# A change to a kernel

A Trainium2 kernel in Tile for eight cores. Each change is traced through the code before it is run; then its result is given, and at the end why.

## The inputs

From the reference program:

~~~python
kernel_name = 'mk_prb_d1_jaxref_r4_a31bfd'
_drawn_inputs = setup_float32
def setup_float32(seed: int=0):
    np.random.seed(seed)
    _w = jnp.asarray
    def _L0_attn_setup():
        import jax, jax.numpy as jnp
        import numpy as np
        import math
        B, L, D_MODEL = (2, 512, 256)
        NUM_HEADS = 16
        FEATURE_DIM = 16
        HEAD_DIM = D_MODEL // NUM_HEADS
        EPS = 1e-12
        def taylor_exp(x):
            d = x.shape[-1]
            r2 = math.sqrt(2.0)
            rd = math.sqrt(d)
            rrd = math.sqrt(rd)
            x2 = (x[..., :, None] * x[..., None, :]).reshape(*x.shape[:-1], d * d) / r2
            ones = jnp.ones_like(x[..., :1])
            return jnp.concatenate([ones, x / rrd, x2 / rd], axis=-1)
        key = jax.random.key(0)
        k0, k1, k2, k3, k4 = jax.random.split(key, 5)
        hidden_states = jax.random.normal(k0, (B, L, D_MODEL), dtype=jnp.float32)
        s = 1.0 / math.sqrt(D_MODEL)
        Wq = jax.random.normal(k1, (FEATURE_DIM * NUM_HEADS, D_MODEL), dtype=jnp.float32) * s
        Wk = jax.random.normal(k2, (FEATURE_DIM * NUM_HEADS, D_MODEL), dtype=jnp.float32) * s
        Wv = jax.random.normal(k3, (NUM_HEADS * HEAD_DIM, D_MODEL), dtype=jnp.float32) * s
        Wo = jax.random.normal(k4, (D_MODEL, NUM_HEADS * HEAD_DIM), dtype=jnp.float32) * s
        return {'hidden_states': hidden_states, 'Wq': Wq, 'Wk': Wk, 'Wv': Wv, 'Wo': Wo}
    _L0_attn_in = _L0_attn_setup()
    def _L0_ffn_setup():
        import jax, jax.numpy as jnp
        import numpy as np
        E = 8
        TOP_K = 2
        DIM = 256
        HID = 512
        key = jax.random.key(0)
        k1, k2, k3, k4, k5 = jax.random.split(key, 5)
        s = 0.02
        x = jax.random.normal(k1, (2, 512, DIM), dtype=jnp.float32)
        Wg = jax.random.normal(k2, (DIM, E), dtype=jnp.float32) * s
        W1 = jax.random.normal(k3, (E, DIM, HID), dtype=jnp.float32) * s
        W2 = jax.random.normal(k4, (E, DIM, HID), dtype=jnp.float32) * s
        W3 = jax.random.normal(k5, (E, HID, DIM), dtype=jnp.float32) * s
        return {'x': x, 'Wg': Wg, 'W1': W1, 'W2': W2, 'W3': W3}
    _L0_ffn_in = _L0_ffn_setup()
    _d = {'L0_attn_hidden_states': _L0_attn_in['hidden_states'], 'L0_attn_Wq': _L0_attn_in['Wq'], 'L0_attn_Wk': _L0_attn_in['Wk'], 'L0_attn_Wv': _L0_attn_in['Wv'], 'L0_attn_Wo': _L0_attn_in['Wo'], 'L0_ffn_Wg': _L0_ffn_in['Wg'], 'L0_ffn_W1': _L0_ffn_in['W1'], 'L0_ffn_W2': _L0_ffn_in['W2'], 'L0_ffn_W3': _L0_ffn_in['W3']}
    _x0 = _d['L0_attn_hidden_states']
    _d['L0_attn_hidden_states'] = jax.random.normal(jax.random.fold_in(jax.random.key(0), 1), (8, 512, 256), dtype=_x0.dtype)
    del _x0
    return _d
def setup_float32(seed=0):
    import zlib
    import numpy as np
    out = dict(_drawn_inputs(seed))
    spreads = {}
    factors = {'L0_ffn_Wg': 3.884, 'L0_ffn_W1': 3.387, 'L0_ffn_W2': 3.356, 'L0_ffn_W3': 3.354}
    for name, (base, spread) in spreads.items():
        noise = np.random.default_rng([zlib.crc32(name.encode()), seed]).standard_normal(out[name].shape)
        drawn = base * np.exp(spread * noise) if base else spread * noise
        out[name] = jnp.asarray(drawn.astype(out[name].dtype))
    for name, factor in factors.items():
        out[name] = (out[name] * factor).astype(out[name].dtype)
    return out
def setup_inputs():
    return {k: jnp.asarray(v).astype(jnp.bfloat16) for k, v in setup_float32(0).items()}
~~~

## The kernel

This version passes the check below. Lines that stand in the diff are not repeated here, as marked.

~~~python
import concourse.bass as bass
import concourse.tile as tile
from concourse import mybir
from concourse.libnrt import PhysicalAddress, get_dma_mask_from_physical, logical_to_physical_core_id
F32 = mybir.dt.float32
BF16 = mybir.dt.bfloat16
U32 = mybir.dt.uint32
AF = mybir.ActivationFunctionType
OP = mybir.AluOpType
# ... lines 10 to 15 stand in the diff
def kernel(tc: tile.TileContext, ins: dict, outs: list) -> None:
    nc = tc.nc
    x_d = ins["L0_attn_hidden_states"]
    out_d = outs[0]
    from contextlib import ExitStack
    with ExitStack() as st:
        cst = st.enter_context(tc.sbuf_pool(name="cst", bufs=1))
        wk = st.enter_context(tc.sbuf_pool(name="wk", bufs=3))
        psp = st.enter_context(tc.psum_pool(name="psp", bufs=7))
        accp = st.enter_context(tc.psum_pool(name="accp", bufs=1))
        drp = st.enter_context(tc.tile_pool(name="drp", bufs=1, space=bass.MemoryType.DRAM))
        def bank(shape, dt, name):
            return psp.tile(shape, dt, name=name, tag="ps")
        x_sb = cst.tile([128, NT, D], BF16, name="x_sb")
        xv = x_d[0].rearrange("(j p) c -> p j c", p=128)
        nc.sync.dma_start(out=x_sb[:, 0:2], in_=xv[:, 0:2])
        nc.sync.dma_start(out=x_sb[:, 2:4], in_=xv[:, 2:4])
        wraw = {}
        def load_w(eng, n):
            wraw[n] = cst.tile([128, 2, D], BF16, name=f"raw_{n}")
            eng.dma_start(out=wraw[n][:], in_=ins[f"L0_attn_{n}"][:, :].rearrange("(k p) c -> p k c", p=128))
        load_w(nc.sync, "Wq")
        load_w(nc.sync, "Wk")
        wg_sb = cst.tile([128, 2, E], BF16, name="wg_sb")
        nc.sync.dma_start(out=wg_sb[:], in_=ins["L0_ffn_Wg"][:, :].rearrange("(k p) e -> p k e", p=128))
        load_w(nc.sync, "Wv")
        w1 = cst.tile([128, E, 2, HID], BF16, name="W1")
        w2 = cst.tile([128, E, 2, HID], BF16, name="W2")
        w3 = cst.tile([128, E, 4, D], BF16, name="W3")
        def load_expert(e):
            for t, n in ((w1, "W1"), (w2, "W2"), (w3, "W3")):
                nc.sync.dma_start(out=t[:, e], in_=ins[f"L0_ffn_{n}"][e].rearrange("(k p) f -> p k f", p=128))
        for e in range(E):
            load_expert(e)
            if e == 0:
                load_w(nc.sync, "Wo")
        tiny = cst.tile([128, 1], F32, name="tiny")
        nc.vector.memset(tiny[:], 0.0)
        nc.scalar.activation(out=tiny[:], in_=tiny[:], func=AF.Silu)
        warm = cst.tile([128, 512], BF16, name="warm")
        nc.vector.memset(warm[:], 0.0)
        def keep_warm(n, rhs):
            wps = bank([128, 512], F32, "wps")
            for _ in range(n):
                nc.tensor.matmul(wps[:, :rhs.shape[-1]], lhsT=warm[:, :128], rhs=rhs, start=True, stop=True)
        ident = cst.tile([128, 128], BF16, name="ident")
        nc.gpsimd.memset(ident[:], 0.0)
        nc.gpsimd.affine_select(out=ident[:], in_=ident[:], compare_op=OP.not_equal, fill=1.0, base=0,
                                pattern=[[-1, 128]], channel_multiplier=1)
        nhalf = cst.tile([128, NT], F32, name="nhalf")
        nc.vector.memset(nhalf[:], -0.5)
        ones = cst.tile([128, 128], BF16, name="ones")
        nc.vector.memset(ones[:], 1.0)
        par_i = cst.tile([128, 2], mybir.dt.int32, name="par_i")
        nc.gpsimd.iota(par_i[:], pattern=[[16, 2]], base=0, channel_multiplier=1)
        par_j = cst.tile([128, 2], mybir.dt.int32, name="par_j")
        nc.vector.tensor_scalar(out=par_j[:], in0=par_i[:], scalar1=4, scalar2=1,
                                op0=OP.logical_shift_right, op1=OP.bitwise_and)
        par = cst.tile([128, 2], F32, name="par")
        nc.vector.tensor_scalar(out=par[:], in0=par_j[:], scalar1=-0.25, scalar2=0.25, op0=OP.mult, op1=OP.add)
        tri = cst.tile([128, 128], BF16, name="tri")
        nc.gpsimd.affine_select(out=tri[:], in_=ones[:], compare_op=OP.is_ge, fill=0.0, base=0,
                                pattern=[[1, 128]], channel_multiplier=-1)
        iota8 = cst.tile([128, NT, E], F32, name="iota8")
        nc.gpsimd.iota(iota8[:], pattern=[[0, NT], [1, E]], base=0, channel_multiplier=0,
                       allow_small_or_imprecise_dtypes=True)
        iotac = cst.tile([128, C], BF16, name="iotac")
        v17 = cst.tile([128, NT, H, DH + 1], BF16, name="v17")
        nc.vector.memset(v17[:], 1.0)
        st6 = cst.tile([128, NT, 6], F32, name="st6")
        mv = cst.tile([128, NT, 2], F32, name="mv")
        rstd = cst.tile([128, NT], F32, name="rstd")
        veps = cst.tile([128, NT], F32, name="veps")
        xn = cst.tile([128, NT, D], BF16, name="xn")
        def layernorm(hf):
            js = slice(2 * hf, 2 * hf + 2)
            a, b = 2 * hf, 2 * hf + 1
            nc.vector.bn_stats(out=st6[:, a], in_=x_sb[:, a])
            nc.vector.bn_stats(out=st6[:, b], in_=x_sb[:, b])
            nc.vector.bn_aggr(out=mv[:, a], in_=st6[:, a])
            nc.vector.bn_aggr(out=mv[:, b], in_=st6[:, b])
            nc.vector.tensor_scalar(out=veps[:, js], in0=mv[:, js, 1], scalar1=1e-5, scalar2=None, op0=OP.add)
            nc.gpsimd.tensor_tensor(out=rstd[:, js], in0=veps[:, js], in1=nhalf[:, js], op=OP.pow)
        def normalize(hf):
            for j in range(2 * hf, 2 * hf + 2):
                nc.vector.tensor_scalar(out=xn[:, j], in0=x_sb[:, j], scalar1=mv[:, j, 0:1],
                                        scalar2=rstd[:, j:j + 1], op0=OP.subtract, op1=OP.mult)
        wT = {}
        def weight_T(n, evac):
            wT[n] = cst.tile([128, 2, D], BF16, name=f"T_{n}")
            ps = bank([128, 2, 2, 128], BF16, "wtp")
# ... lines 107 to 113 stand in the diff
            for k in range(2):
                for j in range(2):
                    nc.tensor.transpose(ps[:, k, j], xn[:, 2 * hf + j, k * 128:(k + 1) * 128], ident[:])
            evac(out=xnT[:, hf].rearrange("p k t -> p (k t)"), in_=ps[:].rearrange("p k j c -> p (k j c)"))
        q2 = cst.tile([128, 2, 2, 2, 256], BF16, name="q2")
        kT = cst.tile([128, 2, 2, 256], BF16, name="kT")
        def proj(hf):
            pss = {}
            for n in ("Wq", "Wk"):
                ps = pss[n] = bank([128, 2, 256], F32, "pj")
                for m in range(2):
# ... lines 125 to 142 stand in the diff
            for i in range(2 * hf + 2):
                n0 = max(256 * hf, 128 * i)
                W = 256 * hf + 256 - n0
                att[hf, i] = (cst.tile([128, H, W], BF16, name=f"att{hf}{i}"), n0)
                lst += [(hf, i, m) for m in ((0, 1) if W == 256 else (None,))]
            return lst
        def s_unit(hf, i, m):
            a, n0 = att[hf, i]
            W = a.shape[2]
            q0 = n0 - 256 * hf
            ms = (0, 1) if m is None else (m,)
            pss = [bank([128, 512], F32, f"s{u}") for u in range(4)]
            for z, mm in enumerate(ms):
                for u in range(4):
                    r = 32 * u
                    nc.tensor.matmul(pss[u][:, z * 2 * W:(z + 1) * 2 * W],
                                     lhsT=kT[r:r + 32, i // 2, mm, (i % 2) * 128:(i % 2) * 128 + 128],
                                     rhs=q2[r:r + 32, hf, mm, :, q0:q0 + W], start=True, stop=True)
            av = a[:].rearrange("p (m u b) w -> p m u (b w)", m=2, u=4)
            for u in range(4):
                if m is None:
                    nc.scalar.activation(out=av[:, :, u], in_=pss[u][:].rearrange("p (m f) -> p m f", m=2),
                                         func=AF.Square, bias=1.0, scale=1.0)
                else:
                    nc.scalar.activation(out=av[:, m, u], in_=pss[u][:], func=AF.Square, bias=1.0, scale=1.0)
            if n0 == 128 * i:
                for h0 in range(0, 16, 4) if m is None else range(m * 8, m * 8 + 8, 4):
                    nc.gpsimd.affine_select(out=a[:, h0:h0 + 4, 0:128], in_=a[:, h0:h0 + 4, 0:128],
                                            compare_op=OP.is_ge, fill=0.0, base=0, pattern=[[0, 4], [1, 128]],
                                            channel_multiplier=-1)
        sA, sB = s_units(0), s_units(1)
        xT = cst.tile([128, 2, T], BF16, name="xT")
        cs = cst.tile([128, E], F32, name="cs")
        mcs = cst.tile([128, NT, E], F32, name="mcs")
        cen = cst.tile([128, NT, E], F32, name="cen")
        mx = cst.tile([128, NT, 8], F32, name="mx")
        mi = cst.tile([128, NT, 8], U32, name="mi")
        mif = cst.tile([128, NT, 2], F32, name="mif")
        oh = [cst.tile([128, NT, E], F32, name=f"oh{q}") for q in range(2)]
        mask = cst.tile([128, NT, E], BF16, name="mask")
        posm = cst.tile([128, NT, E], BF16, name="posm")
        dlt = cst.tile([128, NT], F32, name="dlt")
        th = cst.tile([128, NT], F32, name="th")
        wt = cst.tile([128, NT, 2], F32, name="wt")
        cb1 = cst.tile([128, NT, E], F32, name="cb1")
        cb2 = cst.tile([128, NT, E], F32, name="cb2")
        comb = cst.tile([128, NT, E], BF16, name="comb")
        slotp = cst.tile([128, 1], F32, name="slotp")
        nc.gpsimd.iota(slotp[:], pattern=[[0, 1]], base=1, channel_multiplier=1,
                       allow_small_or_imprecise_dtypes=True)
        nc.gpsimd.iota(iotac[:], pattern=[[1, C]], base=1, channel_multiplier=0,
                       allow_small_or_imprecise_dtypes=True)
        P = [cst.tile([128, E, C], BF16, name=f"P{j}") for j in range(NT)]
        def build_P(eng, j, b):
# ... lines 197 to 231 stand in the diff
                ps = bank([128, 4 * C], F32, "gp")
                for jj in range(2):
# ... lines 234 to 240 stand in the diff
        with tc.manual_schedule(engines={ET.PE, ET.DVE, ET.Activation}):
            keep_warm(4, warm[:])
            xtp = bank([128, 2, T], BF16, "xTp")
            for k in range(2):
                for j in range(NT):
                    nc.tensor.transpose(xtp[:, k, j * 128:(j + 1) * 128], x_sb[:, j, k * 128:(k + 1) * 128], ident[:])
            layernorm(0)
            layernorm(1)
            nc.scalar.copy(out=xT[:, 0], in_=xtp[:, 0])
            nc.vector.tensor_copy(out=xT[:, 1], in_=xtp[:, 1])
            weight_T("Wq", nc.scalar.copy)
            csp = bank([128, E], F32, "csp")
            for k in range(2):
                nc.tensor.matmul(csp[:], lhsT=ones[:], rhs=wg_sb[:, k], start=(k == 0), stop=(k == 1))
            weight_T("Wk", nc.scalar.copy)
            lgp = bank([128, NT * E], F32, "lgp")
            for j in range(NT):
# ... lines 258 to 269 stand in the diff
            for j in range(NT):
                nc.vector.max(out=mx[:, j], in_=cen[:, j])
            for j in range(NT):
                nc.vector.max_index(out=mi[:, j], in_max=mx[:, j], in_values=cen[:, j])
            xn_T(1, nc.scalar.copy)
            nc.vector.tensor_tensor(out=dlt[:], in0=mx[:, :, 0], in1=mx[:, :, 1], op=OP.subtract)
            nc.vector.tensor_copy(out=mif[:], in_=mi[:, :, 0:2])
# ... lines 277 to 300 stand in the diff
            nc.gpsimd.tensor_scalar(out=wt[:, :, 1], in0=th[:], scalar1=-0.5, scalar2=0.5, op0=OP.mult, op1=OP.add)
            nc.gpsimd.tensor_tensor(out=cb1[:], in0=oh[0][:], in1=wt[:, :, 0:1].to_broadcast([128, NT, E]), op=OP.mult)
            nc.gpsimd.tensor_tensor(out=cb2[:], in0=oh[1][:], in1=wt[:, :, 1:2].to_broadcast([128, NT, E]), op=OP.mult)
            nc.gpsimd.tensor_tensor(out=comb[:], in0=cb1[:], in1=cb2[:], op=OP.add)
            most = nc.values_load(cni[0:1, 0:1])
            with tc.If(most > C):
                ocomb = cst.tile([128, E, NT], F32, name="ocomb")
                ov = cst.tile([128, E, NT], F32, name="ov")
                nc.vector.tensor_scalar(out=ov[:], in0=posm[:].rearrange("p j e -> p e j"), scalar1=float(C), scalar2=None,
                                        op0=OP.is_gt)
                nc.vector.tensor_tensor(out=ocomb[:], in0=ov[:], in1=comb[:].rearrange("p j e -> p e j"), op=OP.mult)
                oacc = cst.tile([128, NT, D], F32, name="oacc")
                nc.vector.memset(oacc[:], 0.0)
                with tc.For_i(0, E, 1) as ei:
                    oact = wk.tile([128, 4, T], BF16, name="oact", tag="oact", bufs=1)
                    for f in range(4):
                        hp, gp = bank([128, T], F32, "ohp"), bank([128, T], F32, "ogp")
                        for p, w in ((hp, w1), (gp, w2)):
                            for k in range(2):
                                nc.tensor.matmul(p[:], lhsT=w[:, bass.ds(ei, 1), k, f * 128:(f + 1) * 128].rearrange("p e f -> p (e f)"),
                                                 rhs=xnT[:, :, k], start=(k == 0), stop=(k == 1))
                        osl = wk.tile([128, T], BF16, name="osl", tag="osl")
                        nc.scalar.activation(out=osl[:], in_=hp[:], func=AF.Silu)
                        nc.vector.tensor_tensor(out=oact[:, f], in0=gp[:], in1=osl[:], op=OP.mult)
                    for j in range(NT):
                        oy = bank([128, D], F32, "oy")
                        for f in range(4):
                            nc.tensor.matmul(oy[:], lhsT=oact[:, f, j * 128:(j + 1) * 128],
                                             rhs=w3[:, bass.ds(ei, 1), f].rearrange("p e c -> p (e c)"), start=(f == 0), stop=(f == 3))
                        nc.vector.scalar_tensor_tensor(out=oacc[:, j], in0=oy[:],
# ... lines 331 to 349 stand in the diff
        def ffn_hg(hf, e):
            hp = bank([128, 4 * C], F32, "hp")
            gp = bank([128, 4 * C], F32, "gp2")
            for p, w in ((hp, w1), (gp, w2)):
                for f in range(4):
                    for k in range(2):
                        nc.tensor.matmul(p[:, f * C:(f + 1) * C], lhsT=w[:, e, k, f * 128:(f + 1) * 128],
                                         rhs=xg[hf][:, k, e], start=(k == 0), stop=(k == 1))
            sl = wk.tile([128, 4 * C], BF16, name="sl")
            nc.scalar.activation(out=sl[:], in_=hp[:], func=AF.Silu)
            act = wk.tile([128, 4, C], BF16, name="act")
            nc.vector.tensor_tensor(out=act[:].rearrange("p f c -> p (f c)"), in0=gp[:], in1=sl[:], op=OP.mult)
            act_t[hf, e] = act
        def ffn_y(hf, e):
            yps = bank([C, D], F32, "yps")
# ... lines 365 to 382 stand in the diff
            yp = bank([128, H, DH + 1], F32, "yp")
            ypf = yp[:].rearrange("p h d -> p (h d)")
            for i in range(j + 1):
                nc.tensor.matmul(ypf, lhsT=(tri if i == j else ones)[:], rhs=v17[:, i].rearrange("p h d -> p (h d)"),
                                 start=(i == 0), stop=False)
            for h in range(H):
                for i in range(j + 1):
                    a, n0 = att[hf, i]
                    nc.tensor.matmul(yp[:, h], lhsT=a[:, h, j * 128 - n0:j * 128 - n0 + 128], rhs=v17[:, i, h],
                                     start=False, stop=(h == H - 1 and i == j))
            den = wk.tile([128, H], F32, name="den")
            nc.vector.tensor_scalar(out=den[:], in0=yp[:, :, DH], scalar1=2e-12, scalar2=None, op0=OP.add)
            nc.vector.reciprocal(out=den[:], in_=den[:])
            yn = yn_t[j] = wk.tile([128, H, DH], BF16, name="yn")
            nc.vector.tensor_tensor(out=yn[:], in0=yp[:, :, 0:DH], in1=den[:].unsqueeze(2).to_broadcast([128, H, DH]),
                                    op=OP.mult)
        def av_T(j):
            tp = bank([128, 256], BF16, "ytp")
            ynf = yn_t[j][:].rearrange("p h d -> p (h d)")
            for k in range(2):
                nc.tensor.transpose(tp[:, k * 128:(k + 1) * 128], ynf[:, k * 128:(k + 1) * 128], ident[:])
            yT = yT_t[j] = wk.tile([128, 2, 128], BF16, name="yT")
# ... lines 405 to 416 stand in the diff
            every = cst.tile([128, 8, 2 * D], BF16, name="every0")
            with tc.collective(replica_groups=GROUP, shared_outs=[every[:]], sems=1) as cc:
                (recv,) = cc.sems
                cc.remote_dma_broadcast_einops(every[:], mine[:].rearrange("p j c -> p (j c)"), remote_sem=recv,
                                               repeat="R p f -> S p R f")
                cc.wait_inc(recv, 16, acquire=[every[:]])
            for j in range(2):
                nc.sync.dma_start(out=out_d[:, 128 * j:128 * j + 128, :].rearrange("r p c -> p r c"),
                                  in_=every[:, :, j * D:(j + 1) * D])
        def finish_b():
            mine = evac(1)
            every = cst.tile([128, 2, 7, D], BF16, name="every1")
            with tc.collective(replica_groups=GROUP, shared_outs=[every[:]], sems=2) as cc:
                for arm in tc.SwitchCoreId([mybir.EngineType.Pool, mybir.EngineType.SP], n=256):
                    node, first = arm.node_id_4, arm.logical - arm.logical % 8
                    dst = PhysicalAddress.from_phys(logical_to_physical_core_id(first, node), node_id=node)
                    r = arm.logical % 8
                    for j in range(2):
                        if r:
                            cc.remote_dma(every[:, j, r - 1], mine[:, j], remote_sem=cc.sems[j], pid=dst.pnc,
                                          routing_id=dst.rid,
                                          dma_engine_mask=get_dma_mask_from_physical(arm.pa.phys, dst.phys))
                    if r:
                        continue
                    cc.wait_entry_barrier(synchronizes=[every[:]])
                    for j in range(2):
                        n = sum(bin(get_dma_mask_from_physical(logical_to_physical_core_id(first + q, node), dst.phys)).count("1")
                                for q in range(1, 8))
                        r0 = 256 + 128 * j
                        cc.wait_inc(cc.sems[j], n, acquire=[every[:, j]])
                        nc.sync.dma_start(out=out_d[0, r0:r0 + 128, :], in_=mine[:, j])
                        nc.sync.dma_start(out=out_d[1:8, r0:r0 + 128, :].rearrange("r p c -> p r c"), in_=every[:, j])
        units = [(h, e) for h in range(2) for e in range(E)]
# ... lines 450 to 472 stand in the diff
                f()
            if t >= 1:
                ffn_y(*units[t - 1])
            for f in F[t][1]:
# ... lines 477 to 484 stand in the diff
        finish_b()
~~~

## The check

Each version is built for the chip and then run in the instruction-level simulator with its race detector on. The run must end, and the outputs must be finite and agree with the reference within bounds. A version can fail by a data race, a semaphore race, a deadlock, NaN or inf, wrong values, a read of memory that it has not written, or a refusal by the build. The simulator fills memory that was never written with NaN and refuses most reads of bytes that still belong to an earlier tile. Tile gives a tile its slot at its first write; tiles of one tag take their slots in the order in which the code first writes them, while other ready work may be reordered; a deadlock over slots is found when the kernel is built.

## Change 1, to the kernel above

~~~diff
--- before.py
+++ after.py
@@ -10,6 +10,7 @@
 T, D, H, DH, E, HID = 512, 256, 16, 16, 8, 512
 NT = T // 128
 C = 96
+EG = 4
 GROUP = [list(range(8))]
 def input_shard_spec():
     return {"L0_attn_hidden_states": (("core_a", "core_b", "hbm"), None, None)}
@@ -107,7 +108,11 @@
             for k in range(2):
                 for j in range(2):
                     nc.tensor.transpose(ps[:, k, j], wraw[n][:, j, k * 128:(k + 1) * 128], ident[:])
-            evac(out=wT[n][:].rearrange("p k c -> p (k c)"), in_=ps[:].rearrange("p k j c -> p (k j c)"))
+            def take(evac):
+                evac(out=wT[n][:].rearrange("p k c -> p (k c)"), in_=ps[:].rearrange("p k j c -> p (k j c)"))
+            if evac is None:
+                return take
+            take(evac)
         xnT = cst.tile([128, 2, 2, 256], BF16, name="xnT")
         def xn_T(hf, evac):
             ps = bank([128, 2, 2, 128], BF16, "xtp")
@@ -125,18 +130,24 @@
                     for k in range(2):
                         nc.tensor.matmul(ps[:, m], lhsT=wT[n][:, k, m * 128:(m + 1) * 128], rhs=xnT[:, hf, k],
                                          start=(k == 0), stop=(k == 1))
-            nc.scalar.activation(out=q2[:, hf, :, 0], in_=pss["Wq"][:], func=AF.Copy, scale=par[:, 0:1])
-            (nc.vector.tensor_copy if hf else nc.scalar.copy)(out=kT[:, hf, 0], in_=pss["Wk"][:, 0])
-            nc.scalar.activation(out=q2[:, hf, :, 1], in_=pss["Wq"][:], func=AF.Copy, scale=par[:, 1:2])
-            nc.scalar.copy(out=kT[:, hf, 1], in_=pss["Wk"][:, 1])
-        def proj_v(hf):
-            ps = bank([128, 2, 256], F32, "vp")
-            for jj in range(2):
-                for k in range(2):
-                    nc.tensor.matmul(ps[:, jj], lhsT=xnT[:, hf, k, jj * 128:(jj + 1) * 128], rhs=wT["Wv"][:, k],
-                                     start=(k == 0), stop=(k == 1))
+            def scaled(b):
+                nc.scalar.activation(out=q2[:, hf, :, b], in_=pss["Wq"][:], func=AF.Copy, scale=par[:, b:b + 1])
+            if hf:
+                scaled(0)
+                return lambda: scaled(1), [lambda: nc.vector.tensor_copy(out=kT[:, hf], in_=pss["Wk"][:])]
+            for b in range(2):
+                scaled(b)
+                nc.scalar.copy(out=kT[:, hf, b], in_=pss["Wk"][:, b])
+        vps = {}
+        def proj_v(hf, jj):
+            if jj == 0:
+                vps[hf] = bank([128, 2, 256], F32, "vp")
+            for k in range(2):
+                nc.tensor.matmul(vps[hf][:, jj], lhsT=xnT[:, hf, k, jj * 128:(jj + 1) * 128], rhs=wT["Wv"][:, k],
+                                 start=(k == 0), stop=(k == 1))
+        def evac_v(hf):
             nc.vector.tensor_copy(out=v17[:, hf * 2:hf * 2 + 2, :, 0:DH].rearrange("p j h d -> p (j h) d"),
-                                  in_=ps[:].rearrange("p j (h d) -> p (j h) d", d=DH))
+                                  in_=vps[hf][:].rearrange("p j (h d) -> p (j h) d", d=DH))
         att = {}
         def s_units(hf):
             lst = []
@@ -197,35 +208,55 @@
             es = slice(b * 4, b * 4 + 4)
             eng.tensor_tensor(out=P[j][:, es], in0=iotac[:].unsqueeze(1).to_broadcast([128, 4, C]),
                               in1=posm[:, j, es].unsqueeze(2).to_broadcast([128, 4, C]), op=OP.is_equal)
-        Pw = [cst.tile([128, E, C], BF16, name=f"Pw{j}") for j in range(2)]
-        PT = [cst.tile([C, E, 2, 128], BF16, name=f"PT{hf}") for hf in range(2)]
-        def weigh_P(j, b):
-            es = slice(b * 4, b * 4 + 4)
-            nc.gpsimd.tensor_tensor(out=Pw[j][:, es], in0=P[j][:, es],
-                                    in1=comb[:, j, es].unsqueeze(2).to_broadcast([128, 4, C]), op=OP.mult)
-        def build_PT(hf, b, ev):
-            ps = bank([C, 4, 2, 128], BF16, "ptp")
-            for e in range(4):
-                for jj in range(2):
-                    nc.tensor.transpose(ps[:, e, jj], Pw[2 * hf + jj][:, b * 4 + e], ident[:])
-            ev(out=PT[hf][:, b * 4:b * 4 + 4].rearrange("c e j t -> c (e j t)"),
-               in_=ps[:].rearrange("c e j t -> c (e j t)"))
-        pc = cst.tile([128, 2, E, 2], BF16, name="pc")
-        pc_d = drp.tile([32, 128], BF16, name="pc_d")
-        pcT = cst.tile([32, 128], BF16, name="pcT")
-        pb = cst.tile([C, 2, E * 2 * 128], BF16, name="pb")
+        ES = E - EG
+        PT = cst.tile([C, ES, 2, 128], BF16, name="PT")
+        pc = cst.tile([128, 2, ES, 2], BF16, name="pc")
+        pc_d = drp.tile([4 * ES, 128], BF16, name="pc_d")
+        pcT = cst.tile([4 * ES, 128], BF16, name="pcT")
+        pb = cst.tile([C, 2, ES * 2 * 128], BF16, name="pb")
         def bounce():
-            pcT_ps = bank([32, 128], BF16, "pcT_ps")
+            pcT_ps = bank([4 * ES, 128], BF16, "pcT_ps")
             nc.tensor.transpose(pcT_ps[:], pc[:].rearrange("p a e j -> p (a e j)"), ident[:])
             nc.vector.tensor_copy(out=pcT[:], in_=pcT_ps[:])
-            nc.scalar.dma_start(out=pc_d[:], in_=pcT[:])
+            nc.sync.dma_start(out=pc_d[:], in_=pcT[:])
             for a in range(2):
-                nc.sync.dma_start(out=pb[:, a], in_=pc_d[a * 16:a * 16 + 16, :].rearrange("r t -> (r t)").partition_broadcast(C))
-        def bounced_PT(q):
-            sl_ = slice(q * 1024, q * 1024 + 1024)
-            ptf = PT[1][:].rearrange("c e j t -> c (e j t)")[:, sl_]
-            nc.vector.tensor_scalar(out=ptf, in0=pb[:, 0, sl_], scalar1=slotp[:C], scalar2=None, op0=OP.is_equal)
-            nc.gpsimd.tensor_tensor(out=ptf, in0=ptf, in1=pb[:, 1, sl_], op=OP.mult)
+                nc.sync.dma_start(out=pb[:, a], in_=pc_d[a * 2 * ES:(a + 1) * 2 * ES, :].rearrange("r t -> (r t)").partition_broadcast(C))
+        def bounced_PT():
+            ptf = PT[:].rearrange("c e j t -> c (e j t)")
+            nc.vector.tensor_scalar(out=ptf, in0=pb[:, 0], scalar1=slotp[:C], scalar2=None, op0=OP.is_equal)
+            nc.gpsimd.tensor_tensor(out=ptf, in0=ptf, in1=pb[:, 1], op=OP.mult)
+        tq = cst.tile([128, 2, NT, E], F32, name="tq")
+        posq = cst.tile([128, NT, 2], F32, name="posq")
+        rowf = cst.tile([128, NT, 2], F32, name="rowf")
+        row = cst.tile([128, NT, 2], U32, name="row")
+        gw = cst.tile([128, NT, 2], F32, name="gw")
+        y_d = [drp.tile([(E, EG)[hf] * C, D], BF16, name=f"y_d{hf}") for hf in range(2)]
+        gat = [cst.tile([128, D], BF16, name=f"gat{i}") for i in range(8)]
+        base = cst.tile([128, NT, D], F32, name="base")
+        def rows():
+            for q in range(2):
+                nc.vector.tensor_tensor(out=tq[:, q], in0=oh[q][:], in1=posm[:], op=OP.mult)
+            nc.vector.tensor_reduce(out=posq[:].rearrange("p j q -> p q j"), in_=tq[:], axis=mybir.AxisListType.X,
+                                    op=OP.add)
+            nc.vector.scalar_tensor_tensor(out=rowf[:], in0=mif[:], scalar=float(C), in1=posq[:], op0=OP.mult, op1=OP.add)
+            for hf in range(2):
+                js = slice(2 * hf, 2 * hf + 2)
+                nc.vector.tensor_scalar(out=row[:, js], in0=rowf[:, js], scalar1=-1.0,
+                                        scalar2=float((E, EG)[hf] * C - 1), op0=OP.add, op1=OP.min)
+            nc.vector.scalar_tensor_tensor(out=gw[:], in0=posq[:], scalar=float(C), in1=wt[:], op0=OP.is_le, op1=OP.mult)
+            nc.vector.scalar_tensor_tensor(out=gw[:, 2:4], in0=mif[:, 2:4], scalar=float(EG), in1=gw[:, 2:4],
+                                           op0=OP.is_lt, op1=OP.mult)
+        def gather(hf):
+            for j in range(2 * hf, 2 * hf + 2):
+                for q in range(2):
+                    nc.gpsimd.indirect_dma_start(
+                        out=gat[2 * j + q][:], out_offset=None, in_=y_d[hf][:],
+                        in_offset=bass.IndirectOffsetOnAxis(ap=row[:, j, q:q + 1], axis=0))
+        def combine():
+            for j in range(2, 4):
+                for q in range(2):
+                    nc.vector.scalar_tensor_tensor(out=base[:, j], in0=gat[2 * j + q][:], scalar=gw[:, j, q:q + 1],
+                                                   in1=base[:, j] if q else x_sb[:, j], op0=OP.mult, op1=OP.add)
         xg = [cst.tile([128, 2, E, C], BF16, name=f"xg{hf}") for hf in range(2)]
         def dispatch(hf, b):
             for k in range(2):
@@ -234,7 +265,7 @@
                     nc.tensor.matmul(ps[:], lhsT=xn[:, 2 * hf + jj, k * 128:(k + 1) * 128],
                                      rhs=P[2 * hf + jj][:, b * 4:b * 4 + 4].rearrange("p e c -> p (e c)"),
                                      start=(jj == 0), stop=(jj == 1))
-                (nc.vector.tensor_copy if (k, (hf, b) == (0, 0), (hf, b) == (0, 1)) in ((0, 0, 1), (1, 0, 1), (1, 0, 0)) else nc.scalar.copy)(
+                (nc.vector.tensor_copy if (k, (hf, b) == (0, 0), (hf, b) == (0, 1)) in ((0, 0, 1), (1, 0, 1), (1, 0, 0), (1, 1, 0)) else nc.scalar.copy)(
                     out=xg[hf][:, k, b * 4:b * 4 + 4].rearrange("p e c -> p (e c)"), in_=ps[:])
         cni = cst.tile([128, 1], mybir.dt.int32, name="cni")
         ET = mybir.EngineType
@@ -258,12 +289,13 @@
                 for k in range(2):
                     nc.tensor.matmul(lgp[:, j * E:(j + 1) * E], lhsT=xT[:, k, j * 128:(j + 1) * 128], rhs=wg_sb[:, k],
                                      start=(k == 0), stop=(k == 1))
+            take_v = weight_T("Wv", None)
             normalize(0)
             nc.vector.tensor_copy(out=cs[:], in_=csp[:])
             nc.vector.tensor_tensor(out=mcs[:], in0=cs[:].unsqueeze(1).to_broadcast([128, NT, E]),
                                     in1=mv[:, :, 0:1].to_broadcast([128, NT, E]), op=OP.mult)
             xn_T(0, nc.scalar.copy)
-            keep_warm(1, xT[:, 0])
+            take_v(nc.scalar.copy)
             nc.vector.tensor_tensor(out=cen[:], in0=lgp[:].rearrange("p (j e) -> p j e", e=E), in1=mcs[:],
                                     op=OP.subtract)
             normalize(1)
@@ -277,24 +309,26 @@
             nc.vector.tensor_tensor(out=dlt[:], in0=dlt[:], in1=rstd[:], op=OP.mult)
             nc.scalar.activation(out=th[:], in_=dlt[:], func=AF.Tanh, scale=0.5)
             proj(0)
+            proj_v(0, 0)
             for q in range(2):
                 nc.vector.tensor_tensor(out=oh[q][:], in0=iota8[:], in1=mif[:, :, q:q + 1].to_broadcast([128, NT, E]),
                                         op=OP.is_equal)
             nc.vector.tensor_tensor(out=mask[:], in0=oh[0][:], in1=oh[1][:], op=OP.add)
+            pp = bank([128, 512], F32, "pp")
+            for j in range(NT):
+                if j % 2:
+                    nc.tensor.matmul(pp[:, j * E:(j + 1) * E], lhsT=ones[:], rhs=mask[:, j - 1], start=True, stop=False)
+                nc.tensor.matmul(pp[:, j * E:(j + 1) * E], lhsT=tri[:], rhs=mask[:, j], start=(j % 2 == 0), stop=True)
             cnp = bank([128, 2 * E], F32, "cnp")
             for hf in range(2):
                 for j in range(2):
                     nc.tensor.matmul(cnp[:, hf * E:hf * E + E], lhsT=ones[:], rhs=mask[:, 2 * hf + j],
                                      start=(j == 0), stop=(j == 1))
-            nc.vector.tensor_reduce(out=cni[:], in_=cnp[:], axis=mybir.AxisListType.X, op=OP.max)
-            pp = bank([128, 512], F32, "pp")
-            for j in range(NT):
-                if j % 2:
-                    nc.tensor.matmul(pp[:, j * E:(j + 1) * E], lhsT=ones[:], rhs=mask[:, j - 1], start=True, stop=False)
-                nc.tensor.matmul(pp[:, j * E:(j + 1) * E], lhsT=tri[:], rhs=mask[:, j], start=(j % 2 == 0), stop=True)
             nc.vector.tensor_tensor(out=posm[:], in0=pp[:, :NT * E].rearrange("p (j e) -> p j e", e=E), in1=mask[:],
                                     op=OP.mult)
-            keep_warm(2, xT[:, 0])
+            nc.vector.tensor_reduce(out=cni[:], in_=cnp[:], axis=mybir.AxisListType.X, op=OP.max)
+            proj_v(0, 1)
+            take_q1, take_k1 = proj(1)
             for j in range(2):
                 build_P(nc.vector, j, 0)
             nc.gpsimd.tensor_scalar(out=wt[:, :, 0], in0=th[:], scalar1=0.5, scalar2=0.5, op0=OP.mult, op1=OP.add)
@@ -331,19 +365,19 @@
                                                        scalar=ocomb[:, bass.ds(ei, 1), j:j + 1].rearrange("p e j -> p (e j)"),
                                                        in1=oacc[:, j], op0=OP.mult, op1=OP.add)
                 nc.vector.tensor_tensor(out=x_sb[:], in0=x_sb[:], in1=oacc[:], op=OP.add)
-            for j in range(2):
-                build_P(nc.vector, j, 1)
+            evac_v(0)
+            build_P(nc.vector, 0, 1)
             dispatch(0, 0)
-            weight_T("Wv", nc.scalar.copy)
+            build_P(nc.vector, 1, 1)
             s_unit(*sA[0])
+            take_q1()
+            take_k1[0]()
             for b in range(2):
                 for j in range(2, 4):
                     build_P(nc.vector, j, b)
-        for b in range(2):
-            for j in range(2):
-                weigh_P(j, b)
+            rows()
         for a, src in enumerate((posm, comb)):
-            nc.gpsimd.tensor_copy(out=pc[:, a].rearrange("p e j -> p j e"), in_=src[:, 2:4])
+            nc.gpsimd.tensor_copy(out=pc[:, a].rearrange("p e j -> p j e"), in_=src[:, 2:4, EG:])
         acc = [None, None]
         act_t = {}
         y_t = {}
@@ -365,18 +399,29 @@
             act = act_t[hf, e]
             for f in range(4):
                 nc.tensor.matmul(yps[:], lhsT=act[:, f], rhs=w3[:, e, f], start=(f == 0), stop=(f == 3))
-            ysb = wk.tile([C, D], BF16, name="ysb")
+            if t_gathered(hf, e):
+                pair = e // 2
+                if e % 2 == 0:
+                    y_t[hf, pair] = cst.tile([C, 2, D], BF16, name=f"y{hf}{pair}")
+                ysb = y_t[hf, pair][:, e % 2]
+            else:
+                y_t[hf, e] = wk.tile([C, D], BF16, name="ysb")
+                ysb = y_t[hf, e][:]
             if e % 2:
-                nc.scalar.copy(out=ysb[:], in_=yps[:])
+                nc.scalar.copy(out=ysb, in_=yps[:])
             else:
-                nc.vector.tensor_copy(out=ysb[:], in_=yps[:])
-            y_t[hf, e] = ysb
+                nc.vector.tensor_copy(out=ysb, in_=yps[:])
+            if t_gathered(hf, e) and e % 2:
+                nc.sync.dma_start(out=y_d[hf][(e - 1) * C:(e + 1) * C, :].rearrange("(e c) d -> c e d", c=C),
+                                  in_=y_t[hf, pair][:])
+        def t_gathered(hf, e):
+            return hf == 0 or e < EG
         def ffn_scatter(hf, e):
-            if e == 0:
-                acc[hf] = accp.tile([128, 2, D], F32, name="acc", tag="acc")
+            if t_gathered(hf, e):
+                return
             for j2 in range(2):
-                nc.tensor.matmul(acc[hf][:, j2], lhsT=PT[hf][:, e, j2], rhs=y_t[hf, e][:],
-                                 start=(e == 0 and j2 == 0), stop=(e == E - 1 and j2 == 1))
+                nc.tensor.matmul(acc[1][:, j2], lhsT=PT[:, e - EG, j2], rhs=y_t[hf, e][:],
+                                 start=False, stop=(e == E - 1 and j2 == 1))
         yn_t, yT_t = {}, {}
         def av_mm(j):
             hf = j // 2
@@ -405,12 +450,24 @@
             nc.vector.tensor_copy(out=yT[:].rearrange("p k n -> p (k n)"), in_=tp[:])
         def av_o(j):
             yT = yT_t[j]
-            for k in range(2):
-                nc.tensor.matmul(acc[j // 2][:, j % 2], lhsT=yT[:, k], rhs=wT["Wo"][:, k], start=False, stop=False)
+            if j == 0:
+                acc[0] = bank([128, 2, D], F32, "acc0")
+            if j == 2:
+                acc[1] = accp.tile([128, 2, D], F32, name="acc", tag="acc")
+            for k in range(2):
+                nc.tensor.matmul(acc[j // 2][:, j % 2], lhsT=yT[:, k], rhs=wT["Wo"][:, k],
+                                 start=(k == 0 and j in (0, 2)), stop=(k == 1 and j == 1))
+            if j == 1:
+                nc.vector.tensor_tensor(out=base[:, 0:2], in0=acc[0][:], in1=x_sb[:, 0:2], op=OP.add)
         def evac(hf):
             mine = cst.tile([128, 2, D], BF16, name=f"mine{hf}")
             for j in range(2):
-                nc.vector.tensor_tensor(out=mine[:, j], in0=acc[hf][:, j], in1=x_sb[:, 2 * hf + j], op=OP.add)
+                if hf:
+                    nc.vector.tensor_tensor(out=mine[:, j], in0=acc[hf][:, j], in1=base[:, 2 * hf + j], op=OP.add)
+                else:
+                    for q in range(2):
+                        nc.vector.scalar_tensor_tensor(out=mine[:, j] if q else base[:, j], in0=gat[2 * j + q][:],
+                                                       scalar=gw[:, j, q:q + 1], in1=base[:, j], op0=OP.mult, op1=OP.add)
             return mine
         def finish_a():
             mine = evac(0)
@@ -450,23 +507,21 @@
         S = sA[1:] + sB
         F = {t: [[], []] for t in range(16)}
         U = lambda n: [lambda: s_unit(*S[n])]
-        U = lambda n: [lambda: s_unit(*S[n])]
-        F[0] = [U(0), [lambda: dispatch(0, 1), lambda: proj(1), lambda: build_PT(0, 0, nc.vector.tensor_copy)]]
-        F[1] = [[lambda: build_PT(0, 1, nc.vector.tensor_copy)], [lambda: proj_v(0)]]
-        F[2] = [U(1), [lambda: proj_v(1), lambda: weight_T("Wo", nc.vector.tensor_copy)]]
-        F[3] = [U(2), [bounce]]
-        F[4] = [U(3), [lambda: av_mm(0)]]
-        F[5] = [[lambda: av_T(0)], [lambda: dispatch(1, 0)]]
-        F[6] = [U(4), [lambda: av_mm(1), lambda: av_o(0)]]
-        F[7] = [[lambda: dispatch(1, 1)], [lambda: bounced_PT(0), lambda: av_T(1)]]
-        F[8] = [U(5), [lambda: av_o(1), lambda: bounced_PT(1)]]
-        F[9] = [U(6), []]
-        F[10] = [U(7), []]
-        F[11] = [U(8), []]
-        F[12] = [[], [lambda: av_mm(2)]]
-        F[13] = [[lambda: av_T(2)], [lambda: av_mm(3)]]
-        F[14] = [[lambda: av_o(2)], [lambda: av_T(3)]]
-        F[15] = [[lambda: av_o(3)], []]
+        F[0] = [U(0), [lambda: dispatch(0, 1)]]
+        F[1] = [U(1), [lambda: proj_v(1, 0), lambda: proj_v(1, 1), lambda: evac_v(1)]]
+        F[2] = [U(2), [lambda: weight_T("Wo", nc.vector.tensor_copy), bounce]]
+        F[3] = [U(3), [lambda: av_mm(0)]]
+        F[4] = [U(4), [lambda: av_T(0), lambda: dispatch(1, 0)]]
+        F[5] = [U(5), [lambda: av_mm(1), lambda: av_o(0)]]
+        F[6] = [U(6), [lambda: av_T(1)]]
+        F[7] = [U(7), [lambda: av_o(1), lambda: dispatch(1, 1)]]
+        F[8] = [U(8), [lambda: gather(0), bounced_PT]]
+        F[10] = [[], [lambda: av_mm(2)]]
+        F[11] = [[lambda: av_T(2)], [finish_a]]
+        F[12] = [[], [lambda: av_mm(3), lambda: gather(1)]]
+        F[13] = [[lambda: av_o(2)], [lambda: av_T(3)]]
+        F[14] = [[lambda: av_o(3)], []]
+        F[15] = [[], [combine]]
         for t, (hf, e) in enumerate(units):
             ffn_hg(hf, e)
             for f in F[t][0]:
@@ -477,8 +532,6 @@
                 f()
             if t >= 2:
                 ffn_scatter(*units[t - 2])
-            if t == 9:
-                finish_a()
         ffn_y(*units[15])
         ffn_scatter(*units[14])
         ffn_scatter(*units[15])
~~~

### Trace

1. The hunks, in order.
 - `EG = 4` is added.
 - `weight_T` may return `take`, which leaves its bank held.
 - `proj(1)` returns its second scaling and its kT copy. `proj_v` splits per `jj` into `vps`, and `evac_v` reads it later.
 - `Pw`, the old PT and `build_PT` go. PT, pc, pcT and pb shrink to the last `ES` = 4 experts of half 1.
 - New names: `tq, posq, rowf, row, gw, y_d, gat, base`, `rows`, `gather`, `combine`.
 - `dispatch` sends one more copy to VectorE.
 - In the manual block, Wv, proj_v(0) and proj(1) move ahead of the If, and two keep_warm calls go.
 - `ffn_y` stores pairs to DRAM. `ffn_scatter` serves only half 1, e>=4. acc[0] moves to tag "ps".
 - The F table is rewritten, and `finish_a` moves to t=11.

2. Wv. `take_v = weight_T("Wv", None)` transposes into wtp, and `take_v(nc.scalar.copy)` follows xn_T(0). The first reader is `proj_v(0, 0)`, after `proj(0)`, so wT["Wv"] is written before it. On PE the banks before xtp are wps, xTp, Wq, csp, Wk, lgp, Wv: seven. The eighth, xtp, needs one released. wps frees after its own matmuls and xTp after its two copies, and neither copy needs xtp. Closed.

3. Do banks held across the If starve a later tile? Held: vp(0), pjWq(1), pjWk(1). Before the last two come the two pj of half 0, pp and cnp. All seven can be live, but the old ones are freed by ACT and DVE instructions that need no later bank. Inside the If, ohp, ogp and oy have four slots left.
 - After it, `evac_v(0)` frees vp. PE then writes gp0, gp1 and s0 to s3 while the two pj stay held: five free slots for six tiles.
 - gp0 is copied by ACT ahead of the squares. gp1 takes `(1, 1, 0)`, so VectorE copies it after build_P(0,1). Neither copy waits on s3, so s3 obtains a slot.
 - Under a strict ring that leaves out the If's tiles, s3 would want Wq's slot, with `take_q1()` queued on ACT behind the s3 square. A slot is taken from the free ones, however, and gp or vp are free by then. Closed on that allocation rule.

4. PSUM bits in vp. jj=0 finishes with stop. jj=1 starts later with start=True, which clears bits and not data (the Trainium skill's PSUM page), so the jj=0 sums remain. `evac_v` reads after both. For hf=1 both halves and the evacuation stand together in F[1].

5. acc[0]. `start=(k == 0 and j in (0, 2))`: at j=0,k=0 the bank's bits clear. [128,2,256] fp32 is 2048 bytes, exactly one bank. At j=1,k=0 there is no start, columns 256 to 511 have clear bits, and the write overwrites. `base[:, 0:2]` then reads acc[0] from PSUM and x_sb from SBUF: one PSUM input, legal.
 - acc0 is held from F[5] to F[7]. Between lie av_T(1), s_unit 6 and 7, hp/gp and yps. Each is drained by instructions that do not need acc0, so six rotating slots suffice.

6. acc[1]. The first scatter that acts is unit 12, (1,4), at the end of t=14. `av_o(2)` is in F[13][0] and `av_o(3)` in F[14][0], so acc[1] exists and its bank was started. Its column half 1 is first written without start onto cleared bits. Could a scatter pass the starting matmul? Two TensorE accesses to one bank of one tile keep queue order in Tile, so no. The last scatter carries stop, and evac(1) reads after it.

7. y_d coverage. Half 0 has 8*96 = 768 rows. e=1 writes rows 0..191, e=3 rows 192..383, e=5 rows 384..575, and e=7 rows 576..767. Half 1 has 384 rows, from e=1 and e=3. The source [96,2,256] matches "(e c) d -> c e d". Unit 7's ffn_y runs at t=8 before F[8][1], where gather(0) stands. Unit 11, (1,3), runs at t=12 before F[12][1], where gather(1) stands. A DMA reading what another wrote needs the completion wait, and Tile derives that from the DRAM tile. Empty slots hold zero columns of xg, hence y = 0 and finite.

8. Row numbers. The top-2 one-hot times posm, reduced over e, gives the inclusive rank, at least 1 and at most 256, exact in bf16. Row = 96*expert + rank - 1, minimum 0. The largest is 672+255 = 927, clamped to 767. In half 1 it clamps to 383. No index leaves its tile. For the reduction, tq [128,2,4,8] becomes [128,2,4], matching posq as "p q j". `row` is U32 from whole fp32 values.

9. Weights. `gw = (posq <= 96) * wt`, and in half 1 it is multiplied again by (mif < 4). wt and mif are written before `rows()`. Overflow tokens get 0 here, and the If adds them into x_sb before base reads it. Half 1 tokens of experts 4..7 go through PT. No token is counted twice and none is lost.

10. PT. pc columns run (a,e,j): 2*4*2 = 16, so pcT_ps [16,128] is right. pc_d rows a*8..a*8+7 give 1024 elements, as pb[:, a] holds. `src[:, 2:4, EG:]` is [128,2,4], equal to the permuted pc[:, a]. PT's index `e - EG` runs 0..3. slotp starts at 1 and ranks above 96 match nothing. bounce is in F[2], bounced_PT in F[8], and the first use is at t=14.

11. Do later readers find their data? S has 9 units, U(0)..U(8), finishing at t=8; av_mm(2) is at t=10. Half 1 q2 and kT come from `proj(1)`, take_q1 and take_k1 before the loop. av_mm(0) at t=3 follows U(0), and av_mm(1) at t=5 follows U(1). Wo is at F[2], av_o(0) at F[5]. xg[1] is filled at F[4] and F[7], used from t=8. dispatch(0,1) reads P blocks built before the loop.

12. base and gat. base[:,0:2] is written at t=7 and used by finish_a at t=11, after gather(0). base[:,2:4] is first written by combine with q=0 from x_sb, then q=1 reads it. combine at t=15 follows gather(1). evac(1) reads acc[1] and base.

13. Rotation and queues. ysb has four wk tiles in three buffers. Unit 15's tile reuses unit 12's, scattered at t=14. finish_a on SP may hold unit 11's pair store behind its output DMA, but no core's broadcast needs gather(1), so no cross-core cycle forms. Space: about 14 KiB is added and 13 KiB removed per partition.

14. Weighing. No certain fault is found. The likeliest ways to be wrong are the slots held across the If and an operand rule on the indirect DMA from a pool-allocated DRAM tile, on which the Trainium skill does not say more. The riskiest new access is the row-indexed read of y_d, closed by the clamp `op1=OP.min` and by the pair stores issued before `gather`. The forecast is a pass.

Verdict before the run: it passes the check (chance of passing: 80 in 100).

### Result

The version deadlocked.

~~~text
concourse.bass_interp.DeadlockException: Deadlock detected!
Tile ohp_412 (needed by I-392, BassTileConditionalBlock from kernel.py::340) is waiting for a slot of tag 'ps' of pool 'psp' (bufs=7); only 3 of that tag's slots are held (by pj_367, pj_372, vp_345), but this control-flow block can't start until as many are free as its body uses.
If the tiles on a line above must be live at the same time, raise bufs= for their tag or give some of them another tag.
Core 0, ins I-473, InstTensorCopy from kernel.py::149 deadlocked waiting for instruction I-392, BassTileConditionalBlock from kernel.py::340 to start in instruction I-473
Core 0, ins I-474, InstTensorTensor from kernel.py::209 deadlocked waiting for instruction I-473, InstTensorCopy from kernel.py::149 to start in instruction I-474
Core 0, ins I-476, InstMatmult from kernel.py::265 deadlocked waiting for instruction I-392, BassTileConditionalBlock from kernel.py::340 to start in instruction I-476
Core 0, ins I-476, InstMatmult from kernel.py::265 deadlocked waiting for instruction I-467, InstMatmult from kernel.py::362 to start in instruction I-476
Core 0, ins I-477, InstMatmult from kernel.py::265 deadlocked waiting for instruction I-476, InstMatmult from kernel.py::265 to start in instruction I-477
Core 0, ins I-477, InstMatmult from kernel.py::265 deadlocked waiting for instruction I-467, InstMatmult from kernel.py::362 to start in instruction I-477
Core 0, ins I-478, InstTensorCopy from kernel.py::268 deadlocked waiting for instruction I-477, InstMatmult from kernel.py::265 to complete in instruction I-478
Core 0, ins I-478, InstTensorCopy from kernel.py::268 deadlocked waiting for instruction I-392, BassTileConditionalBlock from kernel.py::340 to start in instruction I-478
Core 0, ins I-478, InstTensorCopy from kernel.py::268 deadlocked waiting for instruction I-467, InstMatmult from kernel.py::362 to start in instruction I-478
[cut]
~~~

## Trying a fix

The message says the `tc.If` block, I-392, cannot start: its body uses more slots of tag 'ps' than are free. `psp` has seven; vp_345, pj_367 and pj_372 hold three, so four remain. The body writes eight `ohp`/`ogp` tiles and four `oy` tiles, and the block must get all the slots its body uses before it starts. The change put `proj_v(0, ...)` and `proj(1)` ahead of the If but left `evac_v(0)`, `take_q1()` and `take_k1[0]()` behind it. I-473, the copy in `evac_v`, waits for I-392, which waits for that copy's slot. Step 3 counted four slots as enough. The three evacuations must precede the block; their inputs exist there. Moving them keeps the early matmuls and needs no PSUM beyond the eight banks. The later output is cut.

~~~diff
--- before.py
+++ after.py
@@ -337,4 +337,7 @@
             nc.gpsimd.tensor_tensor(out=cb2[:], in0=oh[1][:], in1=wt[:, :, 1:2].to_broadcast([128, NT, E]), op=OP.mult)
             nc.gpsimd.tensor_tensor(out=comb[:], in0=cb1[:], in1=cb2[:], op=OP.add)
+            evac_v(0)
+            take_q1()
+            take_k1[0]()
             most = nc.values_load(cni[0:1, 0:1])
             with tc.If(most > C):
@@ -366,11 +369,8 @@
                                                        in1=oacc[:, j], op0=OP.mult, op1=OP.add)
                 nc.vector.tensor_tensor(out=x_sb[:], in0=x_sb[:], in1=oacc[:], op=OP.add)
-            evac_v(0)
             build_P(nc.vector, 0, 1)
             dispatch(0, 0)
             build_P(nc.vector, 1, 1)
             s_unit(*sA[0])
-            take_q1()
-            take_k1[0]()
             for b in range(2):
                 for j in range(2, 4):
~~~

All readers of `vp` and of both `pj` banks now stand before the If, so all seven slots can be free for it, as in the passing kernel. The moved instructions need no new bank and only matmuls already issued; the If writes neither `v17`, `q2` nor `kT`. No space is added. The remaining risk is a fault hidden behind this one, most likely in the indirect gathers, the pair stores or the slots of the rewritten schedule. Chance of passing: 80 in 100.

The patched version passed the check.

The run confirms that the deadlock is gone and that no fault hidden behind it fails the check; the patched version was not run on a chip. The patch cures the fault for the check and keeps the early matmuls. It gives up placing `dispatch(0, 0)` and `s_unit(*sA[0])` ahead of `take_q1()`. "The three evacuations must precede the block" is too strong: a body that uses at most four slots would also do.

## Why change 1 failed

A control-flow block whose tiles of a tag are all first written inside it, as here, starts only when as many of that tag's slots are free as its body uses; the message states this for the block. The exact number reserved is not printed. It exceeds four, and it is at most seven, since the version before change 1 passed with the same body and `bufs=7`. That version ran half 1's `proj` in `F[0]` and half 0's `proj_v` in `F[1]`, so no printed `ps` bank had to outlive the If.

On a chip. The build stops while the instructions are being ordered, so no program exists and nothing reaches a chip.

The trace in hindsight. Step 3 asked the right question and closed it falsely: "Inside the If, ohp, ogp and oy have four slots left." It counted three names where the python loops call `bank` twelve times, and assumed that those tiles could rotate through the four free slots inside the block. The `If` is scheduled as one discrete unit, so its demand has to be met before it starts.

The rest of step 3, on gp0 to s3 after the If, treats a point that the failing build never schedules. Step 14 named these slots first among the likeliest ways to be wrong, yet left the count undone. The failing build could not test all the other closings; the patched version then passed the check with them in place.

To carry over. When a change keeps tiles of a tag live across an `If`, subtract them from `bufs` and compare the rest with the slots of that tag that the whole body can take, which may be as many as `bufs` where its python trips, each counted, call for more tiles than that. If their last readers stand behind the block and `tc.manual_schedule` keeps them there, as here, too few free slots is a deadlock at build.
